# A change to a kernel

A Trainium2 kernel in raw Bass. Each change is traced through the code before it is run; then its result is given, and at the end why.

## The inputs

The reference program's inputs, by name, type and shape:

~~~text
x: float32 [16, 100, 512]
ctx_2048: float32 [16, 361, 512]
mask_Bx1xSxS2_ff0: float32 [16, 1, 100, 361]
L0_xattn_Wq: float32 [512, 512]
L0_xattn_bq: float32 [512]
L0_xattn_Wk: float32 [512, 128]
L0_xattn_bk: float32 [128]
L0_xattn_Wv: float32 [512, 128]
L0_xattn_bv: float32 [128]
L0_xattn_Wo: float32 [512, 512]
L0_xattn_bo: float32 [512]
L0_xattn_gamma: float32 [512]
L0_xattn_beta: float32 [512]
L1_xattn_w_q: float32 [512, 512]
L1_xattn_w_k: float32 [512, 512]
L1_xattn_w_v: float32 [512, 512]
L1_xattn_w_o: float32 [512, 512]
L1_xattn_alpha: float32 []
~~~

## The kernel

This version passes the check below. Parts that the changes do not touch are left out, as marked.

~~~python
from contextlib import ExitStack
import concourse.bass as bass
from concourse import mybir
F32 = mybir.dt.float32
F32R = mybir.dt.float32r
ACT = mybir.ActivationFunctionType
ALU = mybir.AluOpType
AX = mybir.AxisListType
B, L, S, H = 16, 100, 361, 512
NH, KVH, HD = 32, 8, 16
J = NH // KVH
P = 128
KT = H // P
SP2 = S + 1
SC = 3
LAST = S - 2 * P
JL = J * L
EPS = 1e-6
LOOP = (2, 14)
STEPS = (-2, B + 2)
# ... lines 21 to 28 stand in the diff
def upto(count):
    return min(count, B) if isinstance(count, int) else count
def emptied(bank, piece, i):
    users = BANK_USERS[bank]
    at = [user[0] for user in users].index(piece)
    for back in range(1, 3 * len(users)):
        behind, before = divmod(at - back, len(users))
# ... lines 36 to 40 left out
def wait(eng, sem, value):
    if not (isinstance(value, int) and value <= 0):
        eng.wait_ge(sem, value)
def hold(eng, sem, value):
    wait(eng, sem, value)
    if not isinstance(value, int):
        eng.nop(nofuse=True)
def ring(b, par, dmas=1):
    return (8 * b - 8 * par + 16) * dmas
def run_steps(nc, eng, body, after=None):
# ... lines 51 to 61 left out
def build(nc, xT_d, x_d, ctxT_d, ctx_d, mask_d, maskT_d, wq_d, wk_d, wv_d, wo_d, bq_d, bk_d, bv_d,
          bo_d, gamma_d, beta_d, w1q_d, w1k_d, w1v_d, w1o_d, alpha_d, out_d):
    with ExitStack() as ctx:
        def sb(name, shape, dt=F32):
            return ctx.enter_context(nc.sbuf_tensor(name, shape, dt))
        def sem(name):
            return ctx.enter_context(nc.semaphore(name))
# ... lines 69 to 71 left out
        work = ctx.enter_context(nc.psum_tensor("work", [P, 2, 512], F32))
        wq_h, wq_l = sb("wq_h", [P, KT, H], F32R), sb("wq_l", [P, KT, H], F32R)
        wk_h, wk_l = sb("wk_h", [P, KT, P], F32R), sb("wk_l", [P, KT, P], F32R)
        wv_h, wv_l = sb("wv_h", [P, KT, P], F32R), sb("wv_l", [P, KT, P], F32R)
        m_h, m_l = sb("m_h", [P, KT, H], F32R), sb("m_l", [P, KT, H], F32R)
        n_w = sb("n_w", [P, KT, H])
        wo_w = sb("wo_w", [P, J, H])
        bq_b, gamma_b, beta_b, bo_b = (sb(n, [L, H]) for n in ("bq_b", "gamma_b", "beta_b", "bo_b"))
# ... lines 80 to 86 stand in the diff
        xT = sb("xT", [P, KT * L])
        cT = sb("cT", [P, KT * SP2])
        x_h, x_l = sb("x_h", [P, JL], F32R), sb("x_l", [P, JL], F32R)
        c_h, c_l = sb("c_h", [P, KT * SP2], F32R), sb("c_l", [P, KT * SP2], F32R)
        q_n = sb("q_n", [L, H])
        q_h, q_l = sb("q_h", [P, JL], F32R), sb("q_l", [P, JL], F32R)
        k_h, k_l = sb("k_h", [P, SP2], F32R), sb("k_l", [P, SP2], F32R)
        vT = sb("vT", [P, SP2])
        va = [sb(f"va{p}", [P, SC, KVH, 2 * HD]) for p in range(2)]
        qs = [sb(f"qs{p}", [66, KVH, JL], F32R) for p in range(2)]
        ks = [sb(f"ks{p}", [66, KVH, SC * P], F32R) for p in range(2)]
        mask_n = [sb(f"mask_n{p}", [L, S]) for p in range(2)]
# ... lines 99 to 102 left out
        pr = sb("pr", [P, 4, SC, JL])
        o_s = [sb(f"o_s{h}", [P, JL]) for h in range(2)]
        o_n, r_b = sb("o_n", [P, JL]), sb("r_b", [P, JL])
# ... lines 106 to 109 left out
        nm1, s1, ra0, ra = sb("nm1", [L, 1]), sb("s1", [L, 1]), sb("ra0", [L, 1]), sb("ra", [L, 1])
        p1, p1_t = sb("p1", [L, SP2]), sb("p1_t", [P, SC, L])
# ... lines 112 to 117 left out
        prep_act, prep_dve, prep_pool, prep_pe = sem("prep_act"), sem("prep_dve"), sem("prep_pool"), sem("prep_pe")
        x_in = sem("x_in")
        c_in = sem("c_in")
        c4_in = sem("c4_in")
        xh_ok, xl_ok, ch_ok, cl_ok = (sem(n) for n in ("xh_ok", "xl_ok", "ch_ok", "cl_ok"))
        q_mm, q_nat, q_tr, qh_ok, ql_ok = (sem(n) for n in ("q_mm", "q_nat", "q_tr", "qh_ok", "ql_ok"))
        k_mm, kh_ok, kl_ok = sem("k_mm"), sem("kh_ok"), sem("kl_ok")
        v_mm, vT_ok, v_tr, va_ok = sem("v_mm"), sem("vT_ok"), sem("v_tr"), sem("va_ok")
        k_out, q_out = sem("k_out"), sem("q_out")
# ... lines 127 to 130 left out
        m_tr, mh_ok, ml_ok = sem("m_tr"), sem("mh_ok"), sem("ml_ok")
# ... lines 132 to 137 left out
        ot_in, r_ok, on_ok = sem("ot_in"), sem("r_ok"), sem("on_ok")
        xn_in, xb_ok = sem("xn_in"), sem("xb_ok")
        y_mm, y_ok, st_ok, mv_ok, ve_ok, rstd_ok, xc_ok, xg_ok, x1_ok = (
            sem(n) for n in ("y_mm", "y_ok", "st_ok", "mv_ok", "ve_ok", "rstd_ok", "xc_ok", "xg_ok", "x1_ok"))
        x1_tr, x1h_ok, x1l_ok = sem("x1_tr"), sem("x1h_ok"), sem("x1l_ok")
        xm_mm, xm_ok, xm_tr, xmt_ok = sem("xm_mm"), sem("xm_ok"), sem("xm_tr"), sem("xmt_ok")
        s1_mm, nm_ok, p1_ok, ra0_ok, ra_ok = (sem(n) for n in ("s1_mm", "nm_ok", "p1_ok", "ra0_ok", "ra_ok"))
        p1_tr, p1t_ok, cn_in, cx_mm, cxt_ok = (sem(n) for n in ("p1_tr", "p1t_ok", "cn_in", "cx_mm", "cxt_ok"))
# ... lines 146 to 149 left out
        def _(sp):
# ... lines 151 to 158 left out
            sp.dma_start(bk_c[:, :], bk_d).then_inc(w_in[1], 16)
# ... lines 160 to 167 left out
            def step(i, par, has):
                odd = 1 - par
                def stack_in(b, p, half):
                    gs = slice(4 * half, 4 * half + 4)
                    for r in range(4):
                        sp.dma_start(ks[p][HD * r:HD * (r + 1), gs, 0:SP2].bitcast(F32),
# ... lines 174 to 178 left out
                def maxima_in(b, half, stack):
                    hold(sp, mh_ok, 2 * b + half + 1)
                    hold(sp, ml_ok, 2 * b + half + 1)
                    for row, t in ((64, mt_h[half]), (65, mt_l[half])):
# ... lines 183 to 196 stand in the diff
                    sp.dma_start(cT[:, :], ctxT_d[b, :, :]).then_inc(c_in, 16)
                if has(0):
                    maxima_in(i, 1, qs[par])
                if has(2):
                    b = i + 2
                    hold(sp, a_mx, NH * (i + 1))
                    sp.dma_start(mask_n[par][:, :], mask_d[b, :, :]).then_inc(mn_in[par], 16)
                if has(-1):
                    b = i - 1
                    hold(sp, os_ok, 2 * b + 2)
                    sp.dma_start(o_dr[odd, P:2 * P, :], o_s[1][:, :]).then_inc(os_out[1], 16)
                    hold(sp, xg_ok, b)
                    sp.dma_start(y[:, :], x_d[b, :, :]).then_inc(xn_in, 16)
# ... lines 210 to 216 stand in the diff
                if has(1):
                    hold(sp, sc_add, 16 * i)
                    hold(sp, sc_pool, 8 * i)
                    sp.dma_start(mask_t[odd][:, :, :], maskT_d[i + 1, :, :, :]).then_inc(mt_in[odd], 16)
                if has(-1):
                    b = i - 1
                    hold(sp, ch_ok, upto(i + 3))
                    hold(sp, cl_ok, upto(i + 3))
                    hold(sp, s1_mm, b)
                    sp.dma_start(cT[:, :], ctxT_d[b, :, :]).then_inc(c4_in, 16)
                    hold(sp, cx_mm, b)
                    sp.dma_start(ctx_n[:, :, :], ctx_d[b, :, :, :]).then_inc(cn_in, 16)
                if has(-2):
                    b = i - 2
                    hold(sp, res_ok, b + 1)
# ... lines 232 to 238 left out
                if has(2):
# ... lines 240 to 243 left out
                    sp.dma_start(q_dr[par, 0, :, :], q_h[:, :].bitcast(F32)).then_inc(q_out, 16)
                    sp.dma_start(q_dr[par, 1, :, :], q_l[:, :].bitcast(F32)).then_inc(q_out, 16)
                    hold(sp, kh_ok, b + 1)
                    hold(sp, kl_ok, b + 1)
                    sp.dma_start(k_dr[par, 0, :, :], k_h[:, :].bitcast(F32)).then_inc(k_out, 16)
                    sp.dma_start(k_dr[par, 1, :, :], k_l[:, :].bitcast(F32)).then_inc(k_out, 16)
# ... lines 250 to 257 left out
        def _(pe):
            bank_read = dict(p1t_ok=p1t_ok, cxt_ok=cxt_ok, res_ok=res_ok, ml_ok=ml_ok, va_ok=va_ok, x1l_ok=x1l_ok,
                             xmt_ok=xmt_ok, p1_ok=p1_ok, q_nat=q_nat, kl_ok=kl_ok, ql_ok=ql_ok, vT_ok=vT_ok,
# ... lines 261 to 263 left out
            pe.wait_ge(prep_dve, 4)
            pe.wait_ge(prep_pool, 9)
            for j in range(J):
                nc.tensor.matmul(o_ps[0:L, :], bv_b[:, :], wo_w[:, j, :], start=(j == 0), stop=False)
            nc.tensor.matmul(o_ps[0:L, :], ones[0:1, :], bo_r[:, :], start=False, stop=True).then_inc(prep_pe, 1)
            def after(i):
                n = i - STEPS[0]
                pe.wait_ge(w_in[2 + n], 32)
# ... lines 272 to 281 stand in the diff
                                              start=(o == 0), stop=(o == KT - 1))
                    mm.then_inc(prep_pe, 1)
                if n == 1:
# ... lines 285 to 289 left out
            def step(i, par, has):
                odd = 1 - par
                def bank(w, piece):
                    name, count = emptied(w, piece, i)
                    wait(pe, bank_read.get(name), count)
                    return work[:, w, :]
                def scores(g):
# ... lines 297 to 310 left out
                def heads(n0, n1):
                    if not has(1):
                        return
                    b = i + 1
                    for n in range(n0, n1):
                        g, j = n // J, n % J
                        if n % (NH // 2) == 0:
                            pe.wait_ge(st_in[n // (NH // 2)], 128 * (b + 1))
                        wait(pe, a_mx, NH * b + n - 1)
                        nc.tensor.matmul(mx_ps[0:L, n % 2, 0:SP2], qs[odd][0:64, g, L * j:L * (j + 1)],
                                         ks[odd][0:64, g, 0:SP2], start=True, stop=True).then_inc(a_mm, 1)
                def values(off, half):
                    if not has(off):
                        return
                    b, p = i + off, (par + off) % 2
                    pe.wait_ge(ex_ok, 8 * b + 4 * half + 4)
                    if half == 0:
                        pe.wait_ge(va_ok, 2 * (b + 1))
                    wait(pe, os_ok, 2 * b + half)
                    for c in range(SC):
                        k = P if c < 2 else LAST
                        for q in range(4):
                            mm = nc.tensor.matmul(o_ps[32 * q:32 * (q + 1), 0:JL], va[p][0:k, c, 4 * half + q, :],
                                                  pr[0:k, q, c, :], start=(c == 0), stop=(c == SC - 1))
                    mm.then_inc(pv_mm, 1)
                def turn_maxima(off, half, w, piece):
                    if not has(off):
                        return
                    b, p = i + off, (par + off) % 2
                    pe.wait_ge(a_mx, NH * b + 16 * (half + 1))
                    dst = bank(w, piece)
                    nc.tensor.matmul(dst[0:16, 0:L], mx[p][:, 16 * half:16 * half + 16], ident[0:L, 0:L],
                                     is_transpose=True, start=True, stop=True).then_inc(m_tr, 1)
                def turn4(w, piece, src, done):
                    dst = bank(w, piece)
                    for j in range(KT):
                        mm = nc.tensor.matmul(dst[:, L * j:L * (j + 1)], src(j), ident[0:L, 0:L],
                                              is_transpose=True, start=True, stop=True)
                    mm.then_inc(done, 1)
                def q_part(k0, k1):
                    if not has(2):
                        return
                    if k0 == 0:
                        pe.wait_ge(xh_ok, i + 3)
                        pe.wait_ge(xl_ok, i + 3)
                        bank(1, "q")
                    for k in range(k0, k1):
                        xs = slice(L * k, L * (k + 1))
                        mm = product(work[0:L, 1, :], x_h[:, xs], x_l[:, xs], wq_h[:, k, :], wq_l[:, k, :], k, KT - 1)
                    if k1 == KT:
                        mm.then_inc(q_mm, 1)
                def ctx_part(piece, w_h, w_l, k0, k1, done):
                    if not has(2):
                        return
                    if k0 == 0:
                        pe.wait_ge(ch_ok, i + 3)
                        pe.wait_ge(cl_ok, i + 3)
                        bank(1, piece)
                    for k in range(k0, k1):
                        cs = slice(SP2 * k, SP2 * (k + 1))
                        mm = product(work[:, 1, 0:SP2], w_h[:, k, :], w_l[:, k, :], c_h[:, cs], c_l[:, cs], k, KT - 1)
                    if k1 == KT:
                        mm.then_inc(done, 1)
                def cx_part(t0, t1):
                    if not has(-2):
                        return
                    if t0 == 0:
                        pe.wait_ge(p1t_ok, 2 * (i - 1))
                        pe.wait_ge(cn_in, 16 * (i - 1))
                        bank(0, "cx")
                    for t in range(t0, t1):
                        for c in range(SC):
                            k = P if c < 2 else LAST
                            mm = nc.tensor.matmul(work[:, 0, L * t:L * (t + 1)], ctx_n[0:k, c, P * t:P * (t + 1)],
                                                  p1_t[0:k, c, :], start=(c == 0), stop=(c == SC - 1))
                    if t1 == KT:
                        mm.then_inc(cx_mm, 1)
                def d_part(k0, k1):
                    if not has(-2):
                        return
                    if k0 == 0:
                        pe.wait_ge(cxt_ok, i - 1)
                        bank(0, "d")
                    for k in range(k0, k1):
                        mm = nc.tensor.matmul(work[0:L, 0, :], turned[:, L * k:L * (k + 1)], n_w[:, k, :],
                                              start=(k == 0), stop=(k == KT - 1))
                    if k1 == KT:
                        mm.then_inc(d_mm, 1)
                def y_part(j0, j1):
# ... lines 400 to 408 stand in the diff
                        mm.then_inc(y_mm, 1)
                def xm_part(k0, k1):
                    if not has(-1):
                        return
                    if k0 == 0:
                        pe.wait_ge(x1h_ok, i)
                        pe.wait_ge(x1l_ok, i)
                        bank(0, "xm")
                    for k in range(k0, k1):
                        xs = slice(L * k, L * (k + 1))
                        mm = product(work[0:L, 0, :], x_h[:, xs], x_l[:, xs], m_h[:, k, :], m_l[:, k, :], k, KT - 1)
                    if k1 == KT:
                        mm.then_inc(xm_mm, 1)
                def s1_part(k0, k1):
                    if not has(-1):
                        return
                    if k0 == 0:
                        pe.wait_ge(xmt_ok, i)
                        pe.wait_ge(c4_in, 16 * i)
                        bank(0, "s1")
                    for k in range(k0, k1):
                        mm = nc.tensor.matmul(work[0:L, 0, 0:SP2], turned[:, L * k:L * (k + 1)],
# ... lines 431 to 442 stand in the diff
                        k = P if c < 2 else LAST
# ... lines 444 to 450 stand in the diff
                        k = P if c < 2 else LAST
# ... lines 452 to 517 stand in the diff
        def _(dve):
            st = pr[:, :, :, :].rearrange("p a b c -> p (a b c)")
            V = nc.vector
            dve.wait_ge(prep_act, 1)
            V.tensor_tensor(wq_l[:, :, :].rearrange("p a b -> p (a b)"), st[:, 0:2048],
                            wq_h[:, :, :].rearrange("p a b -> p (a b)").bitcast(F32), ALU.subtract).then_inc(prep_dve, 1)
            dve.wait_ge(prep_act, 2)
            V.tensor_tensor(wk_l[:, :, :].rearrange("p a b -> p (a b)"), st[:, 2048:2560],
                            wk_h[:, :, :].rearrange("p a b -> p (a b)").bitcast(F32), ALU.subtract).then_inc(prep_dve, 1)
            dve.wait_ge(prep_act, 3)
            V.tensor_tensor(wv_l[:, :, :].rearrange("p a b -> p (a b)"), st[:, 2560:3072],
                            wv_h[:, :, :].rearrange("p a b -> p (a b)").bitcast(F32), ALU.subtract).then_inc(prep_dve, 1)
            dve.wait_ge(w_in[1], 128)
# ... lines 531 to 537 stand in the diff
                if i == STEPS[0]:
                    for t in range(KT):
                        dve.wait_ge(prep_act, 3 + t + 1)
                        src = sc_ps[:, t, :] if t < SC else o_ps[:, :]
                        V.scalar_tensor_tensor(m_l[:, t, :], src, float(H) ** -0.5, m_h[:, t, :].bitcast(F32),
                                               ALU.mult, ALU.subtract).then_inc(prep_dve, 1)
            def step(i, par, has):
                odd = 1 - par
                def add_mask(g):
# ... lines 547 to 555 left out
                    for c in range(2):
                        dve.wait_ge(sc_mm, 24 * b + 3 * g + c + 1)
                        V.tensor_tensor(pr[:, g % 4, c, :].rearrange("p (j l) -> p j l", j=J),
                                        sc_ps[:, c, 0:JL].rearrange("p (j l) -> p j l", j=J),
                                        mask_t[par][:, c, :].unsqueeze(1).to_broadcast([P, J, L]),
                                        ALU.add).then_inc(sc_add, 1)
                def maxima(n0, n1):
                    if not has(1):
                        return
                    b = i + 1
                    if n0 == 0:
                        dve.wait_ge(mn_in[odd], ring(b, odd))
                        wait(dve, m_tr, 2 * (b - 1))
                    for n in range(n0, n1):
                        hold(dve, a_mm, NH * b + n + 1)
                        src = mx_ps[0:L, n % 2, 0:S]
                        V.tensor_tensor_reduce(out=src, in0=src, in1=mask_n[odd][:, :], scale=1.0, scalar=-3.0e38,
                                               op0=ALU.add, op1=ALU.max,
                                               accum_out=mx[odd][:, n:n + 1]).then_inc(a_mx, 1)
                def maxima_low(b, half, w):
                    dve.wait_ge(mh_ok, 2 * b + half + 1)
# ... lines 577 to 583 stand in the diff
                    wait(dve, p1_ok, b)
                    V.tensor_reduce(nm1[:, :], work[0:L, 0, 0:S], AX.X, ALU.max, negate=True).then_inc(nm_ok, 1)
                maxima(0, 2)
                if has(0):
                    maxima_low(i, 1, 1)
                if has(2):
                    b = i + 2
                    dve.wait_ge(xh_ok, b + 1)
# ... lines 592 to 597 stand in the diff
                    dve.wait_ge(p1_ok, b + 1)
                    wait(dve, ra_ok, b)
                    V.reciprocal(ra0[:, :], s1[:, :]).then_inc(ra0_ok, 1)
                    dve.wait_ge(ra0_ok, b + 1)
                    wait(dve, res_ok, b)
# ... lines 603 to 629 stand in the diff
                    dve.wait_ge(xb_ok, b + 1)
                    V.tensor_tensor(y[:, :], work[0:L, 0, :], y[:, :], ALU.add).then_inc(y_ok, 1)
                    dve.wait_ge(y_ok, b + 1)
                    V.bn_stats(stats[:, :], y[:, :]).then_inc(st_ok, 1)
# ... lines 634 to 675 stand in the diff
            st = pr[:, :, :, :].rearrange("p a b c -> p (a b c)")
            A = nc.scalar
            act.wait_ge(w_in[0], 48)
            A.activation(wq_h[:, :, :].rearrange("p a b -> p (a b)"), st[:, 0:2048], ACT.Copy).then_inc(prep_act, 1)
            A.activation(wk_h[:, :, :].rearrange("p a b -> p (a b)"), st[:, 2048:2560], ACT.Copy).then_inc(prep_act, 1)
            A.activation(wv_h[:, :, :].rearrange("p a b -> p (a b)"), st[:, 2560:3072], ACT.Copy).then_inc(prep_act, 1)
            act.wait_ge(prep_act, 3)
            act.wait_ge(prep_dve, 3)
            act.dma_start(st[:, 0:2048], w1q_d).then_inc(w_in[2], 16)
            act.dma_start(st[:, 2048:4096], w1k_d).then_inc(w_in[2], 16)
            def after(i):
                n = i - STEPS[0]
                for t in range(KT):
                    act.wait_ge(prep_pe, 1 + KT * n + t + 1)
                    src = sc_ps[:, t, :] if t < SC else o_ps[:, :]
                    if n == 0:
                        A.activation(m_h[:, t, :], src, ACT.Copy, scale=float(H) ** -0.5).then_inc(prep_act, 1)
                    else:
                        A.activation(n_w[:, t, :], src, ACT.Copy).then_inc(prep_act, 1)
            def step(i, par, has):
                odd = 1 - par
                def copy_scores(g):
                    if not has(0):
                        return
                    b = i
                    act.wait_ge(sc_mm, 24 * b + 3 * g + 3)
                    if g == 0:
                        wait(act, pv_mm, 2 * b)
                    if g == 4:
                        act.wait_ge(pv_mm, 2 * b + 1)
                    A.activation(pr[:, g % 4, 2, :], sc_ps[:, 2, 0:JL], ACT.Copy).then_inc(sc_cp, 1)
                def probabilities(g):
                    if not has(0):
                        return
                    b = i
                    act.wait_ge(sc_add, 2 * (8 * b + g + 1))
                    act.wait_ge(sc_pool, 8 * b + g + 1)
                    t = pr[:, g % 4, :, :].rearrange("p c n -> p (c n)")
                    A.activation(t, t, ACT.Exp).then_inc(ex_ok, 1)
                def output(off, half):
                    if not has(off):
                        return
                    b = i + off
                    act.wait_ge(pv_mm, 2 * b + half + 1)
                    wait(act, os_out[half], 16 * b)
                    A.activation(o_s[half][:, :], o_ps[:, 0:JL], ACT.Copy).then_inc(os_ok, 1)
                def maxima_high(b, half, w):
# ... lines 723 to 761 stand in the diff
                    wait(act, pv_mm, 2 * (b - 1))
                    for c0, c1, k in ((0, 2, P), (2, 3, LAST)):
# ... lines 764 to 799 stand in the diff
                    act.wait_ge(q_mm, upto(i + 3))
# ... lines 801 to 820 stand in the diff
                    wait(act, s1_mm, b)
                    wait(act, d_mm, b)
                    A.activation(turned[:, :], work[:, 0, 0:JL], ACT.Copy).then_inc(xmt_ok, 1)
                probabilities(7)
            run_steps(nc, act, step, after)
        @block.gpsimd
        def _(pool):
            G = nc.gpsimd
# ... lines 829 to 833 left out
            for p in range(2):
                pool.wait_ge(prep_pool, 3 + 3 * p)
                pool.memset(ks[p][0:64, :, SP2:SC * P].bitcast(F32), 0.0).then_inc(prep_pool, 1)
# ... lines 837 to 841 left out
            def step(i, par, has):
                odd = 1 - par
                def add_mask(g):
                    if not has(0):
                        return
                    b = i
                    if g == 0:
                        pool.wait_ge(mt_in[par], ring(b, par))
                    pool.wait_ge(sc_cp, 8 * b + g + 1)
                    t = pr[:, g % 4, 2, :].rearrange("p (j l) -> p j l", j=J)
# ... lines 852 to 868 stand in the diff
                    b = i - 1
                    pool.wait_ge(mv_ok, b + 1)
                    hold(pool, rstd_ok, b)
                    G.tensor_scalar(ve[:, :], mv[:, 1:2], EPS, None, ALU.add).then_inc(ve_ok, 1)
# ... lines 873 to 886 stand in the diff
def kernel(**inputs):
    import numpy as np
    import concourse.bacc as bacc
# ... lines 890 to 893 left out
    def by_head(w):
        return w.reshape(-1, KVH, J, HD).transpose(0, 2, 1, 3).reshape(-1, H)
# ... lines 896 to 899 left out
    cT = np.pad(c.transpose(0, 2, 1), ((0, 0), (0, 0), (0, SP2 - S)))
    arrays = {
        "xT": chunks(x.transpose(0, 2, 1), P, KT).reshape(B, P, -1),
# ... lines 903 to 932 left out
~~~

## The check

Each version is built for the chip and then run in the instruction-level simulator with its race detector on. The run must end, and the outputs must be finite and agree with the reference within bounds. A version can fail by a data race, a semaphore race, a deadlock, NaN or inf, wrong values, a read of memory that it has not written, or a refusal by the build. The simulator fills memory that was never written with NaN and refuses most reads of bytes that still belong to an earlier tile.

## Change 1, to the kernel above

~~~diff
--- before.py
+++ after.py
@@ -21,8 +21,8 @@
 BANK_USERS = (
     (("p1t", -2, "p1t_ok", 2, 2), ("cx", -2, "cxt_ok", 1, 1), ("d", -2, "res_ok", 1, 1), ("y", -1, "y_ok", 1, 1),
      ("x1t", -1, "x1l_ok", 1, 1), ("xm", -1, "xm_ok", 1, 1), ("xmt", -1, "xmt_ok", 1, 1), ("s1", -1, "p1_ok", 1, 1)),
-    (("c1", 0, "ml_ok", 2, 2), ("vt", 1, "va_ok", 2, 2), ("q", 2, "q_nat", 1, 1), ("c0", 1, "ml_ok", 2, 1),
-     ("qt", 2, "ql_ok", 1, 1), ("k", 2, "kl_ok", 1, 1), ("v", 2, "vT_ok", 1, 1)),
+    (("vt", 1, "va_ok", 2, 2), ("c1", 0, "ml_ok", 2, 2), ("q", 2, "q_nat", 1, 1), ("qt", 2, "ql_ok", 1, 1),
+     ("k", 2, "kl_ok", 1, 1), ("c0", 1, "ml_ok", 2, 1), ("v", 2, "vT_ok", 1, 1)),
 )
 def in_range(batch):
     return 0 <= batch < B
@@ -80,7 +80,7 @@
         bk_c, bv_c = sb("bk_c", [P, 1]), sb("bv_c", [P, 1])
         bo_r = sb("bo_r", [1, H])
         alpha_c = sb("alpha_c", [L, 1])
-        half_c, minus_c = sb("half_c", [L, 1]), sb("minus_c", [P, 1])
+        half_c = sb("half_c", [L, 1])
         ident = sb("ident", [P, P])
         ones = sb("ones", [P, L])
         bv_b = sb("bv_b", [P, L])
@@ -183,14 +183,16 @@
                         dst = stack[row:row + 1, 4 * half:4 * half + 4, :].bitcast(F32).rearrange(
                             "p g (j l) -> p (g j) l", j=J)
                         sp.dma_start(dst, t[:, :].bitcast(F32)).then_inc(m_in[half], 16)
+                if has(2):
+                    b = i + 2
+                    hold(sp, xh_ok, b)
+                    hold(sp, xl_ok, b)
+                    sp.dma_start(xT[:, :], xT_d[b, :, :]).then_inc(x_in, 16)
                 if has(1):
                     hold(sp, sc_mm, 24 * i)
                     stack_in(i + 1, odd, 1)
                 if has(2):
                     b = i + 2
-                    hold(sp, xh_ok, b)
-                    hold(sp, xl_ok, b)
-                    sp.dma_start(xT[:, :], xT_d[b, :, :]).then_inc(x_in, 16)
                     hold(sp, ch_ok, b)
                     hold(sp, cl_ok, b)
                     hold(sp, s1_mm, i - 1)
@@ -210,7 +212,7 @@
                     hold(sp, os_out[0], 16 * (b + 1))
                     hold(sp, os_out[1], 16 * (b + 1))
                     hold(sp, y_mm, b)
-                    hold(sp, on_ok, b)
+                    hold(sp, on_ok, J * b)
                     rows = o_dr[odd, :, :].rearrange("(g r) c -> g r c", r=2 * HD)
                     sp.dma_start(r_b[:, :], rows[:, HD:2 * HD, :]).then_inc(ot_in, 16)
                     sp.dma_start(o_n[:, :], rows[:, 0:HD, :]).then_inc(ot_in, 16)
@@ -272,10 +274,10 @@
                 for t in range(KT):
                     dst = sc_ps[:, t, :] if t < SC else o_ps[:, :]
                     if n == 0 and t == SC:
-                        pe.wait_ge(prep_dve, 7)
+                        pe.wait_ge(prep_dve, 6)
                     if n == 1:
                         pe.wait_ge(prep_act, 3 + t + 1)
-                        pe.wait_ge(prep_dve, 7 + t + 1)
+                        pe.wait_ge(prep_dve, 6 + t + 1)
                     for o in range(KT):
                         mm = nc.tensor.matmul(dst, st[:, 512 * o + P * t:512 * o + P * (t + 1)],
                                               st[:, 2048 + 512 * o:2048 + 512 * (o + 1)],
@@ -400,9 +402,9 @@
                     if not has(-1):
                         return
                     if j0 == 0:
-                        pe.wait_ge(on_ok, i)
                         bank(0, "y")
                     for j in range(j0, j1):
+                        pe.wait_ge(on_ok, J * (i - 1) + j + 1)
                         mm = nc.tensor.matmul(work[0:L, 0, :], o_n[:, L * j:L * (j + 1)], wo_w[:, j, :],
                                               start=(j == 0), stop=(j == J - 1))
                     if j1 == J:
@@ -431,12 +433,9 @@
                                               cT[:, SP2 * k:SP2 * (k + 1)], start=(k == 0), stop=(k == KT - 1))
                     if k1 == KT:
                         mm.then_inc(s1_mm, 1)
-                scores(0)
-                heads(0, 2)
-                turn_maxima(0, 1, 1, "c1")
-                values(-1, 1)
-                heads(2, 4)
-                if has(-2):
+                def turn_p1():
+                    if not has(-2):
+                        return
                     pe.wait_ge(p1_ok, i - 1)
                     bank(0, "p1t")
                     for c in range(SC):
@@ -444,7 +443,9 @@
                         mm = nc.tensor.matmul(work[0:k, 0, L * c:L * (c + 1)], p1[:, P * c:P * c + k], ident[0:L, 0:L],
                                               is_transpose=True, start=True, stop=True)
                     mm.then_inc(p1_tr, 1)
-                if has(1):
+                def turn_v():
+                    if not has(1):
+                        return
                     pe.wait_ge(vT_ok, i + 2)
                     bank(1, "vt")
                     for c in range(SC):
@@ -452,66 +453,79 @@
                         mm = nc.tensor.matmul(work[0:k, 1, P * c:P * (c + 1)], vT[:, P * c:P * c + k], ident[:, :],
                                               is_transpose=True, start=True, stop=True)
                     mm.then_inc(v_tr, 1)
+                scores(0)
+                turn_v()
+                heads(0, 2)
+                turn_maxima(0, 1, 1, "c1")
+                values(-1, 1)
+                heads(2, 4)
+                turn_p1()
+                q_part(0, 1)
                 scores(1)
                 heads(4, 5)
-                q_part(0, 1)
+                q_part(1, 3)
                 heads(5, 6)
+                q_part(3, 4)
+                heads(6, 7)
                 cx_part(0, 2)
-                heads(6, 7)
-                cx_part(2, 4)
                 heads(7, 8)
-                q_part(1, 2)
+                cx_part(2, 3)
                 scores(2)
                 heads(8, 9)
-                q_part(2, 4)
+                cx_part(3, 4)
                 heads(9, 10)
-                d_part(0, 1)
+                d_part(0, 2)
                 heads(10, 11)
-                d_part(1, 3)
+                if has(2):
+                    pe.wait_ge(q_nat, i + 3)
+                    turn4(1, "qt", lambda j: q_n[:, P * j:P * (j + 1)], q_tr)
+                d_part(2, 3)
                 heads(11, 12)
                 d_part(3, 4)
                 scores(3)
                 heads(12, 13)
+                ctx_part("k", wk_h, wk_l, 0, 2, k_mm)
+                heads(13, 14)
+                ctx_part("k", wk_h, wk_l, 2, 4, k_mm)
+                heads(14, 15)
                 y_part(0, 1)
-                heads(13, 14)
+                heads(15, 16)
                 y_part(1, 2)
-                heads(14, 15)
+                scores(4)
+                heads(16, 17)
                 y_part(2, 3)
-                heads(15, 16)
+                heads(17, 18)
                 y_part(3, 4)
-                scores(4)
-                heads(16, 18)
                 turn_maxima(1, 0, 1, "c0")
+                heads(18, 19)
                 values(0, 0)
-                heads(18, 20)
-                if has(2):
-                    pe.wait_ge(q_nat, i + 3)
-                    turn4(1, "qt", lambda j: q_n[:, P * j:P * (j + 1)], q_tr)
+                heads(19, 20)
                 scores(5)
-                heads(20, 22)
-                ctx_part("k", wk_h, wk_l, 0, 2, k_mm)
-                heads(22, 23)
-                ctx_part("k", wk_h, wk_l, 2, 4, k_mm)
-                heads(23, 24)
+                heads(20, 21)
+                ctx_part("v", wv_h, wv_l, 0, 1, v_mm)
+                heads(21, 22)
+                ctx_part("v", wv_h, wv_l, 1, 2, v_mm)
+                heads(22, 24)
+                scores(6)
+                heads(24, 25)
                 if has(-1):
                     pe.wait_ge(x1_ok, i)
                     turn4(0, "x1t", lambda j: x1[odd][:, P * j:P * (j + 1)], x1_tr)
-                scores(6)
-                heads(24, 26)
+                heads(25, 26)
+                ctx_part("v", wv_h, wv_l, 2, 4, v_mm)
+                heads(26, 27)
                 xm_part(0, 2)
-                heads(26, 27)
-                xm_part(2, 4)
                 heads(27, 28)
-                ctx_part("v", wv_h, wv_l, 0, 2, v_mm)
+                xm_part(2, 3)
                 scores(7)
                 heads(28, 29)
-                ctx_part("v", wv_h, wv_l, 2, 4, v_mm)
+                xm_part(3, 4)
+                heads(29, 30)
                 if has(-1):
                     pe.wait_ge(xm_ok, i)
                     turn4(0, "xmt", lambda j: xm_n[:, P * j:P * (j + 1)], xm_tr)
-                heads(29, 31)
+                heads(30, 32)
                 s1_part(0, 2)
-                heads(31, 32)
                 s1_part(2, 4)
             run_steps(nc, pe, step, after)
         @block.vector
@@ -531,7 +545,6 @@
             dve.wait_ge(prep_pool, 1)
             V.tensor_scalar(bv_b[:, :], ones[:, :], bv_c[:, 0:1], None, ALU.mult).then_inc(prep_dve, 1)
             V.memset(half_c[:, :], -0.5).then_inc(prep_dve, 1)
-            V.memset(minus_c[:, :], -1.0).then_inc(prep_dve, 1)
             dve.wait_ge(prep_pe, 1)
             V.tensor_copy(bo_b[:, :], o_ps[0:L, :]).then_inc(prep_dve, 1)
             def after(i):
@@ -577,7 +590,15 @@
                     wait(dve, m_in[half], 32 * b)
                     V.scalar_tensor_tensor(mt_l[half][:, :], work[0:16, w, 0:L], -1.0, mt_h[half][:, :].bitcast(F32),
                                            ALU.mult, ALU.subtract).then_inc(ml_ok, 1)
-                add_mask(0)
+                def normalise(j):
+                    if not has(-1):
+                        return
+                    b, cols = i - 1, slice(L * j, L * (j + 1))
+                    if j == 0:
+                        dve.wait_ge(ot_in, 32 * (b + 1))
+                    V.reciprocal(r_b[:, cols], r_b[:, cols]).then_inc(r_ok, 1)
+                    dve.wait_ge(r_ok, J * b + j + 1)
+                    V.tensor_tensor(o_n[:, cols], o_n[:, cols], r_b[:, cols], ALU.mult).then_inc(on_ok, 1)
                 if has(-2):
                     b = i - 2
                     dve.wait_ge(s1_mm, b + 1)
@@ -592,6 +613,7 @@
                     wait(dve, q_mm, b)
                     wait(dve, xm_mm, i - 1)
                     V.tensor_tensor(x_l[:, :], xT[:, :], x_h[:, :].bitcast(F32), ALU.subtract).then_inc(xl_ok, 1)
+                add_mask(0)
                 maxima(2, 4)
                 if has(-2):
                     b = i - 2
@@ -603,27 +625,43 @@
                     V.tensor_scalar(ra[:, :], ra0[:, :], alpha_c[:, 0:1], None, ALU.mult).then_inc(ra_ok, 1)
                 add_mask(1)
                 maxima(4, 8)
-                add_mask(2)
-                maxima(8, 9)
                 if has(2):
                     b = i + 2
                     dve.wait_ge(q_mm, b + 1)
                     wait(dve, q_tr, b)
                     V.tensor_tensor(q_n[:, :], work[0:L, 1, :], bq_b[:, :], ALU.add).then_inc(q_nat, 1)
-                maxima(9, 12)
-                if has(-1):
-                    dve.wait_ge(ot_in, 32 * i)
-                    V.reciprocal(r_b[:, :], r_b[:, :]).then_inc(r_ok, 1)
-                    dve.wait_ge(r_ok, i)
-                    V.tensor_tensor(o_n[:, :], o_n[:, :], r_b[:, :], ALU.mult).then_inc(on_ok, 1)
+                add_mask(2)
+                maxima(8, 9)
+                normalise(0)
+                maxima(9, 10)
+                normalise(1)
+                maxima(10, 11)
+                if has(2):
+                    b = i + 2
+                    dve.wait_ge(qh_ok, b + 1)
+                    wait(dve, q_out, 32 * b)
+                    V.scalar_tensor_tensor(q_l[:, :], work[:, 1, 0:JL], 0.25, q_h[:, :].bitcast(F32),
+                                           ALU.mult, ALU.subtract).then_inc(ql_ok, 1)
+                normalise(2)
+                maxima(11, 12)
+                normalise(3)
+                add_mask(3)
                 if has(-2):
                     b = i - 2
                     dve.wait_ge(d_mm, b + 1)
                     dve.wait_ge(ra_ok, b + 1)
                     V.scalar_tensor_tensor(x1[par][:, :], work[0:L, 0, :], ra[:, 0:1], x1[par][:, :],
                                            ALU.mult, ALU.add).then_inc(res_ok, 1)
-                add_mask(3)
-                maxima(12, 16)
+                maxima(12, 14)
+                if has(2):
+                    b = i + 2
+                    dve.wait_ge(kh_ok, b + 1)
+                    wait(dve, k_out, 32 * b)
+                    V.scalar_tensor_tensor(k_l[:, :], work[:, 1, 0:SP2], bk_c[:, 0:1], k_h[:, :].bitcast(F32),
+                                           ALU.add, ALU.subtract).then_inc(kl_ok, 1)
+                maxima(14, 16)
+                add_mask(4)
+                maxima(16, 18)
                 if has(-1):
                     b = i - 1
                     dve.wait_ge(y_mm, b + 1)
@@ -634,42 +672,28 @@
                     dve.wait_ge(st_ok, b + 1)
                     hold(dve, ve_ok, b)
                     V.bn_aggr(mv[:, :], stats[:, :]).then_inc(mv_ok, 1)
-                maxima(16, 18)
                 if has(1):
                     maxima_low(i + 1, 0, 1)
+                maxima(18, 19)
                 if has(-1):
                     b = i - 1
                     dve.wait_ge(rstd_ok, b + 1)
                     dve.wait_ge(mv_ok, b + 1)
                     V.tensor_scalar(y[:, :], y[:, :], mv[:, 0:1], rstd[:, 0:1], ALU.subtract, ALU.mult).then_inc(xc_ok, 1)
-                maxima(18, 20)
-                add_mask(4)
-                if has(2):
-                    b = i + 2
-                    dve.wait_ge(qh_ok, b + 1)
-                    wait(dve, q_out, 32 * b)
-                    V.scalar_tensor_tensor(q_l[:, :], work[:, 1, 0:JL], 0.25, q_h[:, :].bitcast(F32),
-                                           ALU.mult, ALU.subtract).then_inc(ql_ok, 1)
-                maxima(20, 22)
+                maxima(19, 20)
                 add_mask(5)
-                maxima(22, 24)
-                if has(2):
-                    b = i + 2
-                    dve.wait_ge(kh_ok, b + 1)
-                    wait(dve, k_out, 32 * b)
-                    V.scalar_tensor_tensor(k_l[:, :], work[:, 1, 0:SP2], bk_c[:, 0:1], k_h[:, :].bitcast(F32),
-                                           ALU.add, ALU.subtract).then_inc(kl_ok, 1)
+                maxima(20, 24)
+                add_mask(6)
+                maxima(24, 25)
                 if has(-1):
                     b = i - 1
                     dve.wait_ge(x1h_ok, b + 1)
                     wait(dve, xm_mm, b)
                     dve.wait_ge(q_mm, upto(i + 3))
                     V.tensor_tensor(x_l[:, :], work[:, 0, 0:JL], x_h[:, :].bitcast(F32), ALU.subtract).then_inc(x1l_ok, 1)
-                maxima(24, 26)
-                add_mask(6)
-                maxima(26, 29)
+                maxima(25, 28)
                 add_mask(7)
-                maxima(29, 32)
+                maxima(28, 32)
             run_steps(nc, dve, step, after)
         @block.scalar
         def _(act):
@@ -723,39 +747,6 @@
                     act.wait_ge(m_tr, 2 * b + half + 1)
                     wait(act, m_in[half], 32 * b)
                     A.activation(mt_h[half][:, :], work[0:16, w, 0:L], ACT.Copy, scale=-1.0).then_inc(mh_ok, 1)
-                copy_scores(0)
-                if has(-2):
-                    b = i - 2
-                    act.wait_ge(nm_ok, b + 1)
-                    wait(act, p1_tr, b)
-                    wait(act, ra0_ok, b)
-                    A.activation(p1[:, 0:S], work[0:L, 0, 0:S], ACT.Exp, bias=nm1[:, 0:1],
-                                 accum_out=s1[:, :]).then_inc(p1_ok, 1)
-                if has(0):
-                    maxima_high(i, 1, 1)
-                if has(2):
-                    b = i + 2
-                    act.wait_ge(x_in, 16 * (b + 1))
-                    wait(act, q_mm, b)
-                    wait(act, xl_ok, b)
-                    wait(act, xm_mm, i - 1)
-                    wait(act, x1l_ok, i - 1)
-                    A.activation(x_h[:, :], xT[:, :], ACT.Copy).then_inc(xh_ok, 1)
-                output(-1, 1)
-                if has(2):
-                    b = i + 2
-                    act.wait_ge(c_in, 16 * (b + 1))
-                    wait(act, v_mm, b)
-                    wait(act, cl_ok, b)
-                    A.activation(c_h[:, :], cT[:, :], ACT.Copy).then_inc(ch_ok, 1)
-                if has(-2):
-                    b = i - 2
-                    act.wait_ge(p1_tr, b + 1)
-                    wait(act, cx_mm, b)
-                    A.activation(p1_t[:, 0:2, :].rearrange("p c l -> p (c l)"), work[:, 0, 0:2 * L],
-                                 ACT.Copy).then_inc(p1t_ok, 1)
-                    A.activation(p1_t[0:LAST, 2, :], work[0:LAST, 0, 2 * L:3 * L], ACT.Copy).then_inc(p1t_ok, 1)
-                probabilities(0)
                 if has(1):
                     b = i + 1
                     act.wait_ge(v_tr, b + 1)
@@ -764,36 +755,70 @@
                         A.activation(va[odd][0:k, c0:c1, :, 0:HD].rearrange("p c g d -> p (c g) d"),
                                      work[0:k, 1, P * c0:P * c1].rearrange("p (n d) -> p n d", d=HD),
                                      ACT.Copy).then_inc(va_ok, 1)
+                if has(-2):
+                    b = i - 2
+                    act.wait_ge(nm_ok, b + 1)
+                    wait(act, p1_tr, b)
+                    wait(act, ra0_ok, b)
+                    A.activation(p1[:, 0:S], work[0:L, 0, 0:S], ACT.Exp, bias=nm1[:, 0:1],
+                                 accum_out=s1[:, :]).then_inc(p1_ok, 1)
+                if has(2):
+                    b = i + 2
+                    act.wait_ge(x_in, 16 * (b + 1))
+                    wait(act, q_mm, b)
+                    wait(act, xl_ok, b)
+                    wait(act, xm_mm, i - 1)
+                    wait(act, x1l_ok, i - 1)
+                    A.activation(x_h[:, :], xT[:, :], ACT.Copy).then_inc(xh_ok, 1)
+                if has(0):
+                    maxima_high(i, 1, 1)
+                output(-1, 1)
+                copy_scores(0)
+                if has(-2):
+                    b = i - 2
+                    act.wait_ge(p1_tr, b + 1)
+                    wait(act, cx_mm, b)
+                    A.activation(p1_t[:, 0:2, :].rearrange("p c l -> p (c l)"), work[:, 0, 0:2 * L],
+                                 ACT.Copy).then_inc(p1t_ok, 1)
+                    A.activation(p1_t[0:LAST, 2, :], work[0:LAST, 0, 2 * L:3 * L], ACT.Copy).then_inc(p1t_ok, 1)
+                if has(2):
+                    b = i + 2
+                    act.wait_ge(c_in, 16 * (b + 1))
+                    wait(act, v_mm, b)
+                    wait(act, cl_ok, b)
+                    A.activation(c_h[:, :], cT[:, :], ACT.Copy).then_inc(ch_ok, 1)
+                probabilities(0)
                 copy_scores(1)
+                probabilities(1)
                 if has(-2):
                     b = i - 2
                     act.wait_ge(cx_mm, b + 1)
                     wait(act, d_mm, b)
                     act.wait_ge(s1_mm, b + 1)
                     A.activation(turned[:, :], work[:, 0, 0:JL], ACT.Copy).then_inc(cxt_ok, 1)
-                probabilities(1)
                 copy_scores(2)
-                probabilities(2)
-                copy_scores(3)
-                probabilities(3)
-                copy_scores(4)
-                if has(1):
-                    maxima_high(i + 1, 0, 1)
-                output(0, 0)
                 if has(2):
                     b = i + 2
                     act.wait_ge(q_tr, b + 1)
                     wait(act, q_out, 32 * b)
                     wait(act, ql_ok, b)
                     A.activation(q_h[:, :], work[:, 1, 0:JL], ACT.Copy, scale=0.25).then_inc(qh_ok, 1)
-                probabilities(4)
-                copy_scores(5)
+                probabilities(2)
+                copy_scores(3)
                 if has(2):
                     b = i + 2
                     act.wait_ge(k_mm, b + 1)
                     wait(act, k_out, 32 * b)
                     wait(act, kl_ok, b)
                     A.activation(k_h[:, :], work[:, 1, 0:SP2], ACT.Identity, bias=bk_c[:, 0:1]).then_inc(kh_ok, 1)
+                probabilities(3)
+                if has(1):
+                    maxima_high(i + 1, 0, 1)
+                output(0, 0)
+                copy_scores(4)
+                probabilities(4)
+                copy_scores(5)
+                probabilities(5)
                 if has(-1):
                     b = i - 1
                     act.wait_ge(x1_tr, b + 1)
@@ -801,20 +826,19 @@
                     act.wait_ge(xl_ok, upto(i + 3))
                     wait(act, xm_mm, b)
                     A.activation(x_h[:, :], work[:, 0, 0:JL], ACT.Copy).then_inc(x1h_ok, 1)
-                probabilities(5)
                 copy_scores(6)
+                if has(2):
+                    b = i + 2
+                    act.wait_ge(v_mm, b + 1)
+                    wait(act, v_tr, b)
+                    A.activation(vT[:, :], work[:, 1, 0:SP2], ACT.Copy).then_inc(vT_ok, 1)
+                probabilities(6)
                 if has(-1):
                     b = i - 1
                     act.wait_ge(xm_mm, b + 1)
                     wait(act, xm_tr, b)
                     A.activation(xm_n[:, :], work[0:L, 0, :], ACT.Copy).then_inc(xm_ok, 1)
-                probabilities(6)
                 copy_scores(7)
-                if has(2):
-                    b = i + 2
-                    act.wait_ge(v_mm, b + 1)
-                    wait(act, v_tr, b)
-                    A.activation(vT[:, :], work[:, 1, 0:SP2], ACT.Copy).then_inc(vT_ok, 1)
                 if has(-1):
                     b = i - 1
                     act.wait_ge(xm_tr, b + 1)
@@ -852,17 +876,17 @@
                     G.tensor_tensor(t, t, mask_t[par][:, 2, :].unsqueeze(1).to_broadcast([P, J, L]),
                                     ALU.add).then_inc(sc_pool, 1)
                 add_mask(0)
-                if has(-1):
-                    b = i - 1
-                    pool.wait_ge(xn_in, 16 * (b + 1))
-                    pool.wait_ge(prep_dve, 7)
-                    G.tensor_tensor(y[:, :], y[:, :], bo_b[:, :], ALU.add).then_inc(xb_ok, 1)
                 if has(2):
                     b = i + 2
                     pool.wait_ge(ch_ok, b + 1)
                     wait(pool, v_mm, b)
                     G.tensor_tensor(c_l[:, :], cT[:, :], c_h[:, :].bitcast(F32), ALU.subtract).then_inc(cl_ok, 1)
                 add_mask(1)
+                if has(-1):
+                    b = i - 1
+                    pool.wait_ge(xn_in, 16 * (b + 1))
+                    pool.wait_ge(prep_dve, 6)
+                    G.tensor_tensor(y[:, :], y[:, :], bo_b[:, :], ALU.add).then_inc(xb_ok, 1)
                 add_mask(2)
                 add_mask(3)
                 if has(-1):
@@ -873,14 +897,18 @@
                     pool.wait_ge(ve_ok, b + 1)
                     wait(pool, xc_ok, b)
                     G.tensor_tensor(rstd[:, :], ve[:, :], half_c[:, :], ALU.pow).then_inc(rstd_ok, 1)
+                add_mask(4)
+                if has(-1):
+                    b = i - 1
                     pool.wait_ge(xc_ok, b + 1)
                     if not isinstance(b, int) or b >= 2:
                         pool.wait_ge(out_ok[odd], ring(b - 2, odd))
                     G.tensor_tensor(x1[odd][:, :], y[:, :], gamma_b[:, :], ALU.mult).then_inc(xg_ok, 1)
                     pool.wait_ge(xg_ok, b + 1)
                     G.tensor_tensor(x1[odd][:, :], x1[odd][:, :], beta_b[:, :], ALU.add).then_inc(x1_ok, 1)
-                for g in range(4, KVH):
-                    add_mask(g)
+                add_mask(5)
+                add_mask(6)
+                add_mask(7)
             run_steps(nc, pool, step)
 _INS = ("xT", "x", "ctxT", "ctx", "mask", "maskT", "wq", "wk", "wv", "wo", "bq", "bk", "bv", "bo",
         "gamma", "beta", "w1q", "w1k", "w1v", "w1o", "alpha")
~~~

### Trace

1. Hunks in order.
 - `BANK_USERS`: bank 1 order becomes vt, c1, q, qt, k, c0, v (it was c1, vt, q, c0, qt, k, v).
 - `minus_c` and its memset go. `prep_dve` waits drop from 7 to 6 on PE (with `6 + t + 1`) and on Pool.
 - SP: the `xT` load moves ahead of `stack_in(i + 1, odd, 1)`, with its two holds.
 - SP: the hold before the `r_b`/`o_n` loads becomes `on_ok >= J * b`.
 - PE: `y_part` waits `on_ok` per j; `turn_p1`/`turn_v` become functions; the step order is rewritten, with `turn_v()` ahead of `turn_maxima(0, 1, 1, "c1")` and `values(-1, 1)`.
 - DVE: `normalise(j)` replaces the whole-tile reciprocal and multiply; `q_l`, `k_l`, masks and maxima are reordered.
 - ACT: the step is reordered; the `va` copy comes first.
 - Pool: `c_l`, `xb`, masks and the x1 work are reordered.

2. `prep_dve` counts. `wq_l`, `wk_l`, `wv_l` give 1 to 3, `bv_b` 4, `half_c` 5, `bo_b` 6. PE needs the `o_ps` copy done: 6 is right. The `m_l` writes give 7 to 10, and `6 + t + 1` for t = 0..3 names the same values. Pool's wait for 6 also covers `half_c`, and it stays ahead of the `ALU.pow` in Pool's order. No printed line still names `minus_c`.

3. `normalise`. J = 4, L = 100, so columns 0:100 to 300:400 cover JL = 400. `r_ok` reaches `4b + j + 1` by the increment just issued, and the wait separates the reciprocal from its DVE reader. `on_ok` reaches `4b + 4` per batch. PE at step i waits `J * (i - 1) + j + 1`, the same number with b = i - 1. SP's hold `J * b` means all four multiplies of batch b - 1 are finished, and `y_mm >= b` covers the matmul reads of `o_n`. Counts agree.

4. `xT` load on SP: the holds `xh_ok >= b` and `xl_ok >= b` travel with it, covering both readers of `xT`. The write is protected.

5. Does PE's call order match the table? Bank 0: p1t, cx, d, y, x1t, xm, xmt, s1, as listed. Bank 1: `turn_v` (vt), c1, `q_part`, qt, `ctx_part("k")`, c0, `ctx_part("v")`, as listed. The order matches, but every bank 1 entry except k now waits for a different predecessor's reader, so those waits need following.

6. Bank 1, c1. `turn_maxima(0, 1, 1, "c1")` runs `dst = bank(w, piece)`, which waits on what `emptied` returns. c1 is at index 1, so `back` = 1 names vt of the same step, with `"va_ok", 2, 2`: two increments per batch. The tail of `emptied` is left out. The printed entry and the scan backwards say that c1 waits for the `va` copies of vt's batch, i + 1. The bytes demand it too: vt fills `work[0:k, 1, P * c:P * (c + 1)]`, and c1 writes `dst[0:16, 0:L]` in the same columns.

7. What does ACT need before it gives that `va_ok`? With b = i + 1 it runs `act.wait_ge(v_tr, b + 1)` and then `wait(act, pv_mm, 2 * (b - 1))`, so `pv_mm >= 2i`. The wait is there because `va[odd]` is the buffer of batch i - 1, still to be read by that batch's second half. Who gives the 2i-th increment? `values(off, half)` adds one per call: `values(0, 0)` at step i makes 2i + 1, and `values(-1, 1)` at step i, for batch i - 1, makes 2i. So ACT's copy at step i needs PE's `values(-1, 1)` of the same step.

8. PE order at step i: `scores(0)`, `turn_v()`, `heads(0, 2)`, `turn_maxima(0, 1, 1, "c1")`, `values(-1, 1)`. The c1 wait on `va_ok` stands in PE's stream ahead of the `values(-1, 1)` matmuls. TensorE's reorder window, as the Trainium skill's TensorE page states, only pulls weight loads ahead; matmuls stay in program order. So nothing carries `values(-1, 1)` past that wait.

9. First trips.
 - i = -2: has(1), has(0) and has(-1) are false; only batch 0's projections run.
 - i = -1: vt for batch 0. ACT's bound is 2 * (0 - 1) = -2, which `wait` skips; has(0) is false, so c1 is absent.
 - i = 0: vt for batch 1. ACT's bound is 0 and is skipped; `va_ok` reaches 4 and c1 for batch 0 goes on. `values(-1, 1)` is absent, and `values(0, 0)` makes `pv_mm` 1.
 - i = 1: vt for batch 2 raises `v_tr` to 3. ACT's next bound is `pv_mm >= 2` with `pv_mm` at 1. PE at c1 needs batch 2's copies, `va_ok >= 6`, with `va_ok` at 4. The increment to 2 is the `values(-1, 1)` behind c1.

 PE waits for ACT and ACT waits for PE. i = 1 lies before `LOOP = (2, 14)`, so these are plain integer values and neither wait is skipped.

10. Can another increment break the cycle? On the printed lines `pv_mm` rises only in `values`, and `va_ok` only in the ACT copy. ACT's order puts the `va` copy ahead of `maxima_high`, `output(-1, 1)` and everything else in its step, so ACT does nothing more. In the old order c1 and `values(-1, 1)` came before vt, and the next bank 1 piece, q, waited for `va_ok` after the values had been issued, so no cycle stood there.

11. Remaining places, briefly. The q, qt, k chain of DVE and ACT keeps matching order: q_nat, q_tr, `qh_ok`, `ql_ok`, `kh_ok`, `kl_ok`, then c0, then v. Pool's `xc_ok` wait after `add_mask(4)` needs only DVE work placed after DVE's own `add_mask(4)`. Neither adds an earlier fault.

12. The hang of step 9 should occur on every schedule, at step i = 1, before any output of batch 0 is complete. No data race or wrong value is indicated earlier. The unseen tail of `emptied` is the one reservation: if it skipped vt, c1 would overwrite vt unread. The forecast is a deadlock between PE and ACT over `va_ok` and `pv_mm`.

Verdict before the run: it deadlocks (chance of passing: 3 in 100).

### Result

The version deadlocked.

~~~text
DeadlockException: Deadlock detected!
simulate(): machine quiescent with 12 timeline(s) still parked — deadlock:
  Core 0: PE waits for DVE, DVE waits for PE.
  The program has branches, so an instruction said to be still to come may never run.
  Core 0: PE is stuck at I-1006 (Matmult, kernel.py:322): a_mx (Sem137) is 48 and must be >= 49. DVE I-5242 (ISA, kernel.py:585) would add 1, but comes 4 instructions after I-2889, where DVE is stuck; 143 more instructions would add to it.
  Core 0: DVE is stuck at I-2889 (EventSemaphore, just before kernel.py:571): pv_mm (Sem148) is 0 and must be >= 1. PE I-1020 (Matmult, kernel.py:335) would add 1, but comes 13 instructions after I-1006, where PE is stuck; 11 more instructions would add to it.
  Core 0: PL is stuck at I-4835 (TensorTensor, kernel.py:876): sc_cp (Sem145) is 4 and must be >= 5. ACT I-4127 (Activation, kernel.py:730) would add 1, but co
~~~

## Trying a fix

PE needs `a_mx` >= 49 and reads 48: 32 * 1 + 18 - 1, so it stands in `heads(18, 19)` of step 0, before `values(0, 0)`. DVE needs `pv_mm` >= 1, likely in the left-out part of `add_mask(4)`, which now precedes `maxima(16, 18)`. Only `values(0, 0)` gives that 1; only `maxima(16, 18)` gives the 49. PL's line (`sc_cp` 4, needs 5) follows; the message is cut there. The repair must issue `values(0, 0)` before head 18. Its `ex_ok` comes from `probabilities(3)`, so moving it on PE keeps DVE's new order. The same slip is at c1: steps 7 to 9 hold, but step 1 is never reached. `values(-1, 1)` must precede c1, whose `va_ok` wait needs it through ACT.

~~~diff
--- before.py
+++ after.py
@@ -457,6 +457,6 @@
                 turn_v()
                 heads(0, 2)
+                values(-1, 1)
                 turn_maxima(0, 1, 1, "c1")
-                values(-1, 1)
                 heads(2, 4)
                 turn_p1()
@@ -498,6 +498,6 @@
                 y_part(3, 4)
                 turn_maxima(1, 0, 1, "c0")
+                values(0, 0)
                 heads(18, 19)
-                values(0, 0)
                 heads(19, 20)
                 scores(5)
~~~

Head 18 now follows the `pv_mm` increment that DVE needs, and c1 follows the one that ACT needs. Both moved calls wait only for exponentials and output copies that earlier PE work allows; no count or buffer changes. Following the printed waits through a full step finds no further cycle. The risk is in left-out lines of `scores`, `add_mask`, `emptied` and SP, or a race that the deadlock hid. A pass is likely. Chance of passing: 85 in 100.

The patched version passed the check.

The pass confirms both moves together; it was not run on a chip, and the c1 swap had no run alone. The patch cures the cycle and keeps `turn_v()` and `add_mask(4)` where the change put them. It gives up issuing head 18 before `values(0, 0)`. The forecast's "wait only for exponentials and output copies" is false: `values(0, 0)` also waits for `va_ok`. Its "steps 7 to 9 hold" is false for step 9, whose count of 1 for `pv_mm` was never reached. Its "must issue `values(0, 0)` before head 18" is too strict: putting `add_mask(4)` back behind the maxima on DVE, as in the earlier kernel, would also break this cycle. The wait in `add_mask(4)` was a guess at left-out lines.

## Why change 1 failed

Rule, from `heads` and the buffers: head n waits for the maximum of head n - 2, as `mx_ps` has two places. So no mask that needs `values(0, 0)` may stand on DVE before a maximum that a head ahead of `values(0, 0)` needs. `add_mask(4)` is such a mask: it reuses `pr` slot 4 % 4 = 0, which `values(0, 0)` has still to read. ACT's `act.wait_ge(pv_mm, 2 * b + 1)` for g = 4 shows the same need.

The earlier kernel ran `values(0, 0)` before `heads(18, 20)`, and `add_mask(4)` after `maxima(18, 20)`.

The second rule, for c1: the values that free `va[odd]` must be issued before PE waits for the copies into it. In the earlier kernel c1 and `values(-1, 1)` both stood ahead of vt.

A chip would hang too (not run): the Trainium skill's TensorE page keeps matmuls in program order and VectorE strict FIFO, and its page on hangs lists unsatisfiable semaphore waits.

The trace in hindsight. The forecast of a deadlock was right, but by a wrong cause: the run stops at i = 0 between PE and DVE, not at i = 1 over `va_ok`.

Step 9, "`values(0, 0)` makes `pv_mm` 1", is false: it stays 0. Its "`pv_mm` at 1" for i = 1 falls too. Step 11, "Neither adds an earlier fault", missed `add_mask(4)` ahead of `maxima(16, 18)`. Step 12's "at step i = 1" should be i = 0, and its "deadlock between PE and ACT" should be PE and DVE.

The c1/vt cycle of steps 6 to 10 looks likely from the printed lines, resting on `emptied`'s unseen tail; no run reached it. The patched version lacks it, since `values(-1, 1)` precedes c1.

To carry over. When a step's order is rewritten on two in-order engines, count every cross wait at the moved call on both: here the `a_mx` value needed by the last `heads` before `values(0, 0)` against the `maxima` that DVE issues before `add_mask(4)`, whose buffer slot `values(0, 0)` must free.
